# A change to a kernel

A Trainium2 kernel in Tile for eight cores. Each change is traced through the code before it is run; then its result is given, and at the end why.

## The inputs

From the reference program:

~~~python
kernel_name = 'mk_seq_postln_d1_jaxref_r8_56b916'
_drawn_inputs = setup_float32
def setup_float32(seed: int=0):
    np.random.seed(seed)
    _w = jnp.asarray
    def _L0_attn_setup():
        import jax, jax.numpy as jnp
        import numpy as np
        D_MODEL = 256
        N_QUERY = 4
        N_HEAD = 8
        D_HEAD = D_MODEL // (N_QUERY * N_HEAD)
        D_KV = D_HEAD * N_HEAD
        BATCH, SEQ = (2, 256)
        key = jax.random.key(0)
        ks = jax.random.split(key, 5)
        w_scale = 1.0 / np.sqrt(D_MODEL).astype(np.float32)
        x = jax.random.normal(ks[0], (BATCH, SEQ, D_MODEL), jnp.float32)
        Wq = jax.random.normal(ks[1], (D_MODEL, D_MODEL), jnp.float32) * w_scale
        Wk = jax.random.normal(ks[2], (D_KV, D_MODEL), jnp.float32) * w_scale
        Wv = jax.random.normal(ks[3], (D_KV, D_MODEL), jnp.float32) * w_scale
        memory = jax.random.normal(ks[4], (D_KV, D_KV), jnp.float32) * 0.02
        memory_norm = jnp.ones((D_KV, 1), jnp.float32)
        memory_weight = jnp.ones((1,), jnp.float32)
        return dict(x=x, Wq=Wq, Wk=Wk, Wv=Wv, memory=memory, memory_norm=memory_norm, memory_weight=memory_weight)
    _L0_attn_in = _L0_attn_setup()
    def _L0_ffn_setup():
        import jax, jax.numpy as jnp
        import numpy as np
        D_MODEL = 256
        D_EXPERT = 1024
        EPS = 1e-08
        def ternary_quant(w):
            scale = jnp.mean(jnp.abs(w)) + EPS
            q = jnp.clip(jnp.round(w / scale), -1.0, 1.0) * scale
            return w + jax.lax.stop_gradient(q - w)
        key = jax.random.key(0)
        k_x, k_up, k_gate, k_down = jax.random.split(key, 4)
        std_in = 1.0 / np.sqrt(D_MODEL)
        std_exp = 1.0 / np.sqrt(D_EXPERT)
        return {'x': jax.random.normal(k_x, (4, 256, D_MODEL), dtype=jnp.float32), 'W_up': jax.random.normal(k_up, (D_EXPERT, D_MODEL), dtype=jnp.float32) * std_in, 'W_gate': jax.random.normal(k_gate, (D_EXPERT, D_MODEL), dtype=jnp.float32) * std_in, 'W_down': jax.random.normal(k_down, (D_MODEL, D_EXPERT), dtype=jnp.float32) * std_exp}
    _L0_ffn_in = _L0_ffn_setup()
    _d = {'L0_attn_x': _L0_attn_in['x'], 'L0_attn_Wq': _L0_attn_in['Wq'], 'L0_attn_Wk': _L0_attn_in['Wk'], 'L0_attn_Wv': _L0_attn_in['Wv'], 'L0_attn_memory': _L0_attn_in['memory'], 'L0_attn_memory_norm': _L0_attn_in['memory_norm'], 'L0_attn_memory_weight': _L0_attn_in['memory_weight'], 'L0_ffn_W_up': _L0_ffn_in['W_up'], 'L0_ffn_W_gate': _L0_ffn_in['W_gate'], 'L0_ffn_W_down': _L0_ffn_in['W_down']}
    _x0 = _d['L0_attn_x']
    _d['L0_attn_x'] = jax.random.normal(jax.random.fold_in(jax.random.key(0), 1), (2, 1024, 256), dtype=_x0.dtype)
    del _x0
    return _d
def setup_float32(seed=0):
    import zlib
    import numpy as np
    out = dict(_drawn_inputs(seed))
    spreads = {'L0_attn_memory_norm': (1.0, 0.2)}
    factors = {}
    for name, (base, spread) in spreads.items():
        noise = np.random.default_rng([zlib.crc32(name.encode()), seed]).standard_normal(out[name].shape)
        drawn = base * np.exp(spread * noise) if base else spread * noise
        out[name] = jnp.asarray(drawn.astype(out[name].dtype))
    for name, factor in factors.items():
        out[name] = (out[name] * factor).astype(out[name].dtype)
    return out
def setup_inputs():
    return {k: jnp.asarray(v).astype(jnp.bfloat16) for k, v in setup_float32(0).items()}
~~~

## The kernel

This version passes the check below.

~~~python
import concourse.bass as bass
import concourse.tile as tile
from concourse import mybir
from concourse.libnrt import (
    PhysicalAddress,
    get_dma_mask_from_physical,
    logical_to_physical_core_id,
)
from concourse.masks import make_identity
FP32 = mybir.dt.float32
BF16 = mybir.dt.bfloat16
I32 = mybir.dt.int32
ALU = mybir.AluOpType
AF = mybir.ActivationFunctionType
AX = mybir.AxisListType
ENG = mybir.EngineType
NH, NQ, DH, D, T, E = 8, 4, 8, 256, 1024, 1024
SCALE = float(DH) ** -0.5
def input_shard_spec():
    return {"L0_attn_x": ("core_a", None, None)}
def compute(nc, tc, ins, ytiles, cp, wp, ppool, ps_s, ps_o, ps_m):
    x = ins["L0_attn_x"]
    wq, wk, wv = ins["L0_attn_Wq"], ins["L0_attn_Wk"], ins["L0_attn_Wv"]
    mem, mnorm, mweight = ins["L0_attn_memory"], ins["L0_attn_memory_norm"], ins["L0_attn_memory_weight"]
    wup, wgate, wdown = ins["L0_ffn_W_up"], ins["L0_ffn_W_gate"], ins["L0_ffn_W_down"]
    V, S, P, G, SP = nc.vector, nc.scalar, nc.tensor, nc.gpsimd, nc.sync
    xs = cp.tile([128, 4, 2, D], BF16, name="xs")
    wqs = cp.tile([128, 2, D], BF16, name="wqs")
    wks = cp.tile([64, D], BF16, name="wks")
    wvs = cp.tile([64, D], BF16, name="wvs")
    mem2b = cp.tile([128, 2, 65], BF16, name="mem2b")
    mw = cp.tile([128, 1], BF16, name="mw")
    ident = cp.tile([128, 128], BF16, name="ident")
    wqp = cp.tile([128, 2, NQ, 2, 128], BF16, name="wqp")
    wkp = cp.tile([128, 2, 2, 128], BF16, name="wkp")
    va = cp.tile([128, 8, NH, DH + 1], BF16, name="va")
    ones = cp.tile([128, 128], FP32, name="ones")
    wut = cp.tile([128, 2, E], BF16, name="wut")
    wgt = cp.tile([128, 2, E], BF16, name="wgt")
    wdt = cp.tile([128, 8, D], BF16, name="wdt")
    S.dma_start(out=wqs[:], in_=wq[:, :].rearrange("(o p) d -> p o d", p=128))
    S.dma_start(out=wks[:], in_=wk[:, :])
    S.preload_act_table(AF.Exp)
    V.memset(wqp[:].bitcast(I32), 0)
    make_identity(nc, ident[:])
    G.memset(wkp[:], 0.0)
    G.dma_start(out=wvs[:], in_=wv[:, :])
    G.memset(va[:, :, :, DH : DH + 1], 1.0)
    G.memset(ones[:], 1.0)
    G.dma_start(out=mw[:], in_=mweight[None, :].to_broadcast([128, 1]))
    mem2 = cp.tile([128, 2, 65], FP32, name="mem2")
    G.memset(mem2b[:], 0.0)
    for o in range(2):
        G.dma_start(out=mem2b[o * 64 : o * 64 + 64, o, 0:64], in_=mem[:, :])
        G.dma_start(out=mem2b[o * 64 : o * 64 + 64, o, 64:65], in_=mnorm[:, :])
    G.tensor_copy(mem2[:], mem2b[:])
    j = SP.partition_id() & 3
    for c in range(4):
        off = ((j + c) & 3) * 256
        SP.dma_start(
            out=xs[:, c, :, :],
            in_=x[0, bass.ds(off, 256), :].rearrange("(t p) d -> p t d", p=128),
        )
    SP.dma_start_transpose(out=wut[:], in_=wup[:, :])
    SP.dma_start_transpose(out=wgt[:], in_=wgate[:, :])
    SP.dma_start_transpose(out=wdt[:], in_=wdown[:, :])
    wvt = cp.tile([128, 2, 64], BF16, name="wvt")
    xt = cp.tile([128, 8, 2, 128], BF16, name="xt")
    kp = cp.tile([128, 2, T], BF16, name="kp")
    qp = cp.tile([128, 2, 2, NQ, 128], BF16, name="qp")
    h0 = ps_s.tile([128, 1536], FP32, name="h0", tag="s")
    h1 = ps_s.tile([128, 1536], FP32, name="h1", tag="s")
    ho = ps_o.tile([128, 512], FP32, name="ho", tag="o")
    hs = (h0, h1)
    wqT = [h[:, 0:128].bitcast(BF16) for h in hs]
    xT = [h[:, 512:640].bitcast(BF16).rearrange("p (dh t) -> p dh t", dh=2) for h in hs]
    q0 = [h[:, 1024:1280] for h in hs]
    k0 = h0[:, 128:384]
    wkT = ho[:, 0:64].bitcast(BF16).rearrange("p (dh q) -> p dh q", dh=2)
    for dh in range(2):
        for o in range(2):
            P.transpose(
                wqT[dh][:, o * 128 : (o + 1) * 128], wqs[:, o, dh * 128 : (dh + 1) * 128], ident[:]
            )
    wqp_v = wqp[:].rearrange("p dh q g (r i) -> p dh (q g r) i", r=4)
    V.tensor_copy(wqp_v[:, 0, :, 0:8], wqT[0].rearrange("p (n i) -> p n i", i=8))
    S.copy(wqp_v[:, 1, :, 0:8], wqT[1].rearrange("p (n i) -> p n i", i=8))
    wqc = cp.tile([128, 2, D], BF16, name="wqc")
    G.tensor_copy(wqc[:].rearrange("p dh (n i) -> p dh n i", i=8), wqp_v[:, :, :, 0:8])
    for dh in range(2):
        P.transpose(wkT[:, dh, :], wks[:, dh * 128 : (dh + 1) * 128], ident[0:64, 0:64])
    V.tensor_copy(
        wkp[:].rearrange("p dh g (r i) -> p (dh g r) i", r=4)[:, :, 0:8],
        wkT.rearrange("p dh (n i) -> p (dh n) i", i=8),
    )
    def x_transpose(dst, c, t):
        for dh in range(2):
            P.transpose(dst[:, dh, :], xs[:, c, t, dh * 128 : (dh + 1) * 128], ident[:])
    def k_proj(dst, g, lo, n):
        for dh in range(2):
            P.matmul(
                dst.rearrange("p (t s) -> p t s", t=n),
                wkp[:, dh, g, :],
                xt[:, lo : lo + n, dh, :],
                start=dh == 0,
                stop=dh == 1,
            )
    def q_proj(dst, g, b, qs=range(NQ)):
        for k, q in enumerate(qs):
            for dh in range(2):
                P.matmul(
                    dst[:, k * 128 : (k + 1) * 128],
                    wqp[:, dh, q, g, :],
                    xt[:, b, dh, :],
                    start=dh == 0,
                    stop=dh == 1,
                )
    def v_proj(dst, c):
        for t in range(2):
            for dh in range(2):
                P.matmul(
                    dst[:, t * 64 : (t + 1) * 64],
                    xt[:, c * 2 + t, dh, :],
                    wvt[:, dh, :],
                    start=dh == 0,
                    stop=dh == 1,
                )
    def v_evac(src, c):
        V.tensor_copy(
            va[:, 2 * c : 2 * c + 2, :, 0:8], src.rearrange("p (t h i) -> p t h i", t=2, h=NH)
        )
    x_transpose(xT[0], 0, 0)
    x_transpose(xT[1], 0, 1)
    S.copy(xt[:, 0], xT[0])
    V.tensor_copy(xt[:, 1], xT[1])
    k_proj(k0[:, 0:128], 0, 0, 1)
    q_proj(q0[0], 0, 0, (0, 1))
    V.tensor_copy(kp[:, 0, 0:128], k0[:, 0:128])
    q_proj(q0[1], 0, 0, (2, 3))
    k_proj(k0[:, 128:256], 0, 1, 1)
    S.copy(qp[:, 0, 0, 0:2, :], q0[0].rearrange("p (q s) -> p q s", q=2))
    V.tensor_copy(qp[:, 0, 0, 2:4, :], q0[1].rearrange("p (q s) -> p q s", q=2))
    V.tensor_copy(kp[:, 0, 128:256], k0[:, 128:256])
    order = [
        (t, h) for c in range(4) for g in range(2) for t in (2 * c, 2 * c + 1) for h in range(4 * g, 4 * g + 4)
    ]
    units = [(0, t, h) for t, h in order] + [(1, t, h) for t in range(8) for h in range(NH)]
    groups = [units[u : u + 3] for u in range(0, len(units), 3)]
    NG = len(groups)
    sc, pts, ops = {}, {}, {}
    def scores(i):
        sc[i] = ps_s.tile([128, 1536], FP32, name="sps", tag="s")
        for k, (b, t, h) in enumerate(groups[i]):
            g, r = h // 4, h % 4
            P.matmul(
                sc[i][:, k * 512 : (k + 1) * 512],
                kp[32 * r : 32 * r + 32, g, t * 128 : (t + 1) * 128],
                qp[32 * r : 32 * r + 32, g, b, :, :],
                start=True,
                stop=True,
            )
    def expo(i):
        n = len(groups[i]) * 512
        pts[i] = ppool.tile([128, 1536], BF16, name="pt")
        S.activation(pts[i][:, 0:n], sc[i][:, 0:n], AF.Exp, scale=SCALE)
    def pv(i):
        for k, (b, t, h) in enumerate(groups[i]):
            first = b not in ops
            if first:
                ops[b] = ps_o.tile([128, 512], FP32, name="ops", tag="o")
            for q in range(NQ):
                o = (q * NH + h) * (DH + 1)
                P.matmul(
                    ops[b][:, o : o + DH + 1],
                    pts[i][:, k * 512 + q * 128 : k * 512 + (q + 1) * 128],
                    va[:, t, h, :],
                    start=first and q == 0,
                    stop=t == 7,
                    skip_group_check=True,
                )
    scores(0)
    m = ps_m.tile([128, 512], FP32, name="m", tag="m")
    k_proj(m[:, 0:256], 1, 0, 2)
    V.tensor_copy(kp[:, 1, 0:256], m[:, 0:256])
    scores(1)
    for n, pool in ((0, ps_o), (1, ps_m)):
        q1 = pool.tile([128, 512], FP32, name="q1", tag="o" if n == 0 else "m")
        q_proj(q1, 1, 0, (2 * n, 2 * n + 1))
        V.tensor_copy(
            qp[:, 1, 0, 2 * n : 2 * n + 2, :], q1[:, 0:256].rearrange("p (q s) -> p q s", q=2)
        )
    def values0():
        mm = ps_m.tile([128, 512], FP32, name="m", tag="m")
        wvT = mm[:, 384:448].bitcast(BF16).rearrange("p (dh q) -> p dh q", dh=2)
        for dh in range(2):
            P.transpose(wvT[:, dh, :], wvs[:, dh * 128 : (dh + 1) * 128], ident[0:64, 0:64])
        V.tensor_copy(wvt[:], wvT)
        v_proj(mm[:, 256:384], 0)
        v_evac(mm[:, 256:384], 0)
    slots = {i: [] for i in range(NG)}
    def xchunk(c, vc):
        mm = ps_m.tile([128, 512], FP32, name="m", tag="m")
        if c is not None:
            xTc = mm[:, 0:256].bitcast(BF16).rearrange("p (t dh s) -> p t dh s", t=2, dh=2)
            for t in range(2):
                x_transpose(xTc[:, t], c, t)
            V.tensor_copy(xt[:, 2 * c : 2 * c + 2], xTc)
        if vc is not None:
            v_proj(mm[:, 256:384], vc)
            v_evac(mm[:, 256:384], vc)
    def kchunk(c, g):
        mm = ps_m.tile([128, 512], FP32, name="m", tag="m")
        k_proj(mm[:, 0:256], g, 2 * c, 2)
        V.tensor_copy(kp[:, g, c * 256 : (c + 1) * 256], mm[:, 0:256])
    for s0, c, vc in ((0, 1, None), (4, 2, 1), (8, 3, 2), (11, None, 3)):
        slots[s0].append(lambda c=c, vc=vc: xchunk(c, vc))
        if c is not None:
            slots[s0 + 1].append(lambda c=c: kchunk(c, 0))
            slots[s0 + 2].append(lambda c=c: kchunk(c, 1))
    def qb(g):
        mm = ps_m.tile([128, 512], FP32, name="m", tag="m")
        q_proj(mm, g, 1)
        V.tensor_copy(qp[:, g, 1, :, :], mm[:].rearrange("p (q s) -> p q s", q=NQ))
    slots[15].append(lambda: qb(0))
    slots[17].append(lambda: qb(1))
    sg = cp.tile([128, 2, 256], FP32, name="sg")
    qe = cp.tile([128, 2, 256], FP32, name="qe")
    base = cp.tile([128, 2, D], FP32, name="base")
    wmix = cp.tile([128, 1], FP32, name="wmix")
    wcmp = cp.tile([128, 1], FP32, name="wcmp")
    held = {}
    def qc():
        mm = ps_m.tile([128, 512], FP32, name="m", tag="m")
        held["qc"] = mm
        for o in range(2):
            for dh in range(2):
                P.matmul(
                    mm[:, o * 256 : (o + 1) * 256].rearrange("p (t s) -> p t s", t=2),
                    wqc[:, dh, o * 128 : (o + 1) * 128],
                    xt[:, 0:2, dh, :],
                    start=dh == 0,
                    stop=dh == 1,
                )
    def elu():
        mm = held["qc"][:].rearrange("p (o s) -> p o s", o=2)
        th = cp.tile([128, 1], FP32, name="th")
        S.activation(th[:], mw[:], AF.Tanh, scale=0.5)
        S.activation(qe[:], mm, AF.Exp)
        V.tensor_scalar(wmix[:], th[:], 0.5, 0.5, ALU.mult, ALU.add)
        V.tensor_scalar(wcmp[:], th[:], -0.5, 0.5, ALU.mult, ALU.add)
        V.tensor_scalar(qe[:], qe[:], 1.0, -1.0, ALU.min, ALU.add)
        V.scalar_tensor_tensor(sg[:], mm, 0.0, qe[:], ALU.max, ALU.add)
    def amem(b):
        mm = ps_m.tile([128, 512], FP32, name="m", tag="m")
        av = mm[:, 0:260].rearrange("p (q f) -> p q f", q=NQ)
        for o in range(2):
            P.matmul(
                mm[:, o * 130 : (o + 1) * 130],
                sg[:, o, b * 128 : (b + 1) * 128],
                mem2[:].rearrange("p o f -> p (o f)"),
                start=True,
                stop=True,
            )
        rd = wp.tile([128, NQ], FP32, name="rd")
        V.reciprocal(rd[:], av[:, :, 64])
        V.tensor_scalar(rd[:], rd[:], wmix[:], None, ALU.mult)
        bv = base[:, b, :].rearrange("p (q f) -> p q f", q=NQ)
        V.tensor_tensor(bv, av[:, :, 0:64], rd[:].unsqueeze(2).to_broadcast([128, NQ, 64]), ALU.mult)
        V.tensor_tensor(base[:, b, :], base[:, b, :], xs[:, 0, b, :], ALU.add)
    slots[12].append(qc)
    slots[14].append(elu)
    slots[18].append(lambda: amem(0))
    slots[20].append(lambda: amem(1))
    red = cp.tile([128, 12], FP32, name="red")
    scl = cp.tile([128, 3], FP32, name="scl")
    thr = cp.tile([128, 3], FP32, name="thr")
    nthr = cp.tile([128, 3], FP32, name="nthr")
    hsu = cp.tile([128, 1], FP32, name="hsu")
    call = cp.tile([128, 1], FP32, name="call")
    wts = (wut, wgt, wdt)
    tu = cp.tile([128, 2, E], BF16, name="tu")
    tg = cp.tile([128, 2, E], BF16, name="tg")
    td = cp.tile([128, 8, D], BF16, name="td")
    terns = (tu, tg, td)
    def flat(t):
        return t[:].rearrange("p a b -> p (a b)")
    def abs_piece(k, i):
        V.tensor_reduce(
            red[:, k * 4 + i : k * 4 + i + 1],
            flat(wts[k])[:, i * 512 : (i + 1) * 512],
            AX.X,
            ALU.add,
            apply_absolute_value=True,
        )
    for n in range(12):
        slots[3 + n].append(lambda n=n: abs_piece(n // 4, n % 4))
    def scales():
        mm = ps_m.tile([128, 512], FP32, name="m", tag="m")
        P.matmul(mm[:, 0:12], ones[:], red[:], start=True, stop=True)
        V.tensor_reduce(scl[:], mm[:, 0:12].rearrange("p (k i) -> p k i", k=3), AX.X, ALU.add)
        V.tensor_scalar(scl[:], scl[:], 1.0 / (D * E), 1e-8, ALU.mult, ALU.add)
        V.tensor_scalar(thr[:], scl[:], 0.5, None, ALU.mult)
        V.tensor_scalar(nthr[:], scl[:], -0.5, None, ALU.mult)
        V.tensor_copy(hsu[:], thr[:, 0:1])
        V.tensor_tensor(call[:], scl[:, 1:2], scl[:, 2:3], ALU.mult)
        V.tensor_tensor(call[:], call[:], hsu[:], ALU.mult)
    def ternary(k, i):
        w = flat(wts[k])[:, i * 1024 : (i + 1) * 1024]
        o = flat(terns[k])[:, i * 1024 : (i + 1) * 1024]
        neg = wp.tile([128, 1024], BF16, name="neg")
        G.tensor_scalar(neg[:], w, nthr[:, k : k + 1], None, ALU.is_lt)
        G.tensor_scalar(o, w, thr[:, k : k + 1], None, ALU.is_gt)
        G.tensor_tensor(o, o, neg[:], ALU.subtract)
    slots[16].append(scales)
    for s0, k, i in ((17, 0, 0), (18, 0, 1), (19, 1, 0), (20, 1, 1), (23, 2, 0), (24, 2, 1)):
        slots[s0].append(lambda k=k, i=i: ternary(k, i))
    def layernorm(dsts, src, tag):
        st = wp.tile([128, 6], FP32, name="st" + tag)
        ag = wp.tile([128, 2], FP32, name="ag" + tag)
        v = wp.tile([128, 1], FP32, name="v" + tag)
        w = wp.tile([128, 1], FP32, name="w" + tag)
        y0 = wp.tile([128, 1], FP32, name="ya" + tag)
        y1 = wp.tile([128, 1], FP32, name="yb" + tag)
        y2 = wp.tile([128, 1], FP32, name="yc" + tag)
        a0 = wp.tile([128, 1], FP32, name="aa" + tag)
        a1 = wp.tile([128, 1], FP32, name="ab" + tag)
        V.bn_stats(st[:], src)
        V.bn_aggr(ag[:], st[:])
        V.tensor_scalar(v[:], ag[:, 1:2], 1e-5, None, ALU.add)
        V.tensor_scalar(
            y0[:].bitcast(I32), v[:].bitcast(I32), -0.5, float(0x5F3759DF), ALU.mult, ALU.add
        )
        V.tensor_scalar(w[:], v[:], 0.0625, None, ALU.mult)
        V.scalar_tensor_tensor(a0[:], y0[:], v[:], y0[:], ALU.mult, ALU.mult)
        V.scalar_tensor_tensor(y1[:], a0[:], -3.0, y0[:], ALU.add, ALU.mult)
        V.scalar_tensor_tensor(a1[:], y1[:], w[:], y1[:], ALU.mult, ALU.mult)
        V.scalar_tensor_tensor(y2[:], a1[:], -0.75, y1[:], ALU.add, ALU.mult)
        for d in dsts:
            V.tensor_scalar(d, src, ag[:, 0:1], y2[:], ALU.subtract, ALU.mult)
    class Tail:
        def __init__(self, b):
            self.b = b
            self.t = {}
            self.dps = None
        def norm1(self):
            rec = wp.tile([128, NQ * NH], FP32, name="rec")
            ov = ops[self.b][:, 0:288].rearrange("p (n e) -> p n e", e=DH + 1)
            V.reciprocal(rec[:], ov[:, :, DH])
            xr = wp.tile([128, D], FP32, name="xr")
            V.scalar_tensor_tensor(
                xr[:].rearrange("p (n i) -> p n i", i=DH),
                ov[:, :, 0:DH],
                wcmp[:],
                rec[:].unsqueeze(2).to_broadcast([128, NQ * NH, DH]),
                ALU.mult,
                ALU.mult,
            )
            V.tensor_tensor(xr[:], xr[:], base[:, self.b, :], ALU.add)
            self.x1 = wp.tile([128, D], FP32, name="x1")
            self.x1b = wp.tile([128, D], BF16, name="x1b")
            layernorm([self.x1b[:], self.x1[:]], xr[:], "a")
        def trans(self):
            tps = ps_m.tile([128, 512], FP32, name="m", tag="m")
            tv = tps[:, 0:128].bitcast(BF16)
            for dh in range(2):
                P.transpose(
                    tv[:, dh * 128 : (dh + 1) * 128], self.x1b[:, dh * 128 : (dh + 1) * 128], ident[:]
                )
            self.x1t = wp.tile([128, 2, 128], BF16, name="x1t")
            V.tensor_copy(self.x1t[:], tv.rearrange("p (a s) -> p a s", a=2))
            self.hid = wp.tile([128, 8, 128], BF16, name="hid")
            return tps
        def up(self, e0, n, u=None, g=None):
            if u is None:
                f = ps_m.tile([128, 512], FP32, name="m", tag="m")
                u, g = f[:, 0 : n * 128], f[:, 256 : 256 + n * 128]
            for dst, w in ((u, tu), (g, tg)):
                for k in range(n):
                    for dh in range(2):
                        P.matmul(
                            dst[:, k * 128 : (k + 1) * 128],
                            w[:, dh, (e0 + k) * 128 : (e0 + k + 1) * 128],
                            self.x1t[:, dh, :],
                            start=dh == 0,
                            stop=dh == 1,
                        )
            self.t[e0] = (n, u, g)
        def act(self, e0):
            n, u, g = self.t[e0]
            t = wp.tile([128, 512], FP32, name="t")
            tv = t[:, 0 : n * 128]
            S.activation(tv, u, AF.Tanh, scale=hsu[:])
            V.scalar_tensor_tensor(tv, tv, 1.0, u, ALU.add, ALU.mult)
            V.tensor_tensor(
                self.hid[:, e0 : e0 + n, :].rearrange("p a s -> p (a s)"), tv, g, ALU.mult
            )
        def down(self, ks):
            if 0 in ks and self.dps is None:
                self.dps = ps_m.tile([128, 512], FP32, name="m", tag="m")
            for k in ks:
                P.matmul(
                    self.dps[:, 0:256], self.hid[:, k, :], td[:, k, :], start=k == 0, stop=k == 7
                )
        def norm2(self):
            z = wp.tile([128, D], FP32, name="z")
            V.scalar_tensor_tensor(
                z[:], self.dps[:, 0:256], call[:], self.x1[:], ALU.mult, ALU.add
            )
            layernorm([ytiles[self.b][:]], z[:], "b")
    ta, tb = Tail(0), Tail(1)
    def warm(n):
        mm = ps_m.tile([128, 512], FP32, name="m", tag="m")
        for _ in range(n):
            P.matmul(mm[:], tu[:, 0, 0:128], tu[:, 0, 0:512], start=True, stop=True)
    for i in (40, 41, 42):
        slots[i].append(lambda: warm(2))
    slots[21].append(ta.norm1)
    slots[25].append(ta.trans)
    for n in range(4):
        slots[26 + 2 * n].append(lambda n=n: ta.up(2 * n, 2))
        slots[28 + 2 * n].insert(0, lambda n=n: ta.act(2 * n))
    slots[36].append(lambda: ta.down(range(0, 4)))
    slots[37].append(lambda: ta.down(range(4, 8)))
    slots[37].append(ta.norm2)
    yield
    for i in range(NG):
        expo(i)
        if i + 2 < NG:
            scores(i + 2)
        if i == 0:
            values0()
        pv(i)
        for f in slots[i]:
            f()
    tb.norm1()
    warm(9)
    fm = tb.trans()
    f0 = ps_s.tile([128, 1536], FP32, name="sps", tag="s")
    f1 = ps_s.tile([128, 1536], FP32, name="sps", tag="s")
    fo = ps_o.tile([128, 512], FP32, name="fo", tag="o")
    banks = [f0[:, 0:256], f0[:, 512:768], f0[:, 1024:1280]]
    banks += [f1[:, 0:256], f1[:, 512:768], f1[:, 1024:1280], fo[:, 0:256], fm[:, 256:512]]
    tb.dps = f0[:, 0:512]
    for n in range(4):
        tb.up(2 * n, 2, banks[2 * n], banks[2 * n + 1])
        tb.act(2 * n)
        if n > 0:
            tb.down((2 * n - 2, 2 * n - 1))
    tb.down((6, 7))
    tb.norm2()
def kernel(tc, ins, outs):
    nc = tc.nc
    out = outs[0]
    with (
        tc.tile_pool(name="const", bufs=1) as cp,
        tc.tile_pool(name="work", bufs=2) as wp,
        tc.tile_pool(name="pp", bufs=3) as ppool,
        tc.tile_pool(name="ps_s", bufs=2, space=bass.MemoryType.PSUM) as ps_s,
        tc.tile_pool(name="ps_o", bufs=1, space=bass.MemoryType.PSUM) as ps_o,
        tc.tile_pool(name="ps_m", bufs=1, space=bass.MemoryType.PSUM) as ps_m,
    ):
        recv = cp.tile([128, 2, 8, D], BF16, name="recv")
        ytiles = [cp.tile([128, D], BF16, name="y%d" % b) for b in range(2)]
        out_v = out[:, :, :].flatten_outer_dims().rearrange("(r b p) d -> p b r d", b=2, p=128)
        with (
            tc.manual_schedule(engines={ENG.PE, ENG.Activation, ENG.DVE, ENG.Pool, ENG.SP}),
        ):
            stages = compute(nc, tc, ins, ytiles, cp, wp, ppool, ps_s, ps_o, ps_m)
            next(stages)
            with tc.collective(replica_groups=[list(range(8))], shared_outs=[recv[:]], sems=2) as cc:
                for _ in stages:
                    pass
                gather(nc, tc, cc, out_v, recv, ytiles)
def gather(nc, tc, cc, out_v, recv, ytiles):
    for arm in tc.SwitchCoreId([ENG.Pool, ENG.SP, ENG.Activation]):
        node = arm.pa.node_id
        rank = arm.logical % 8
        root = logical_to_physical_core_id(arm.logical - rank, node, trn_type="TRN2")
        if rank == 0:
            cc.wait_entry_barrier(synchronizes=[recv[:]])
            for b in range(2):
                nc.scalar.dma_start(out=out_v[:, b, 0, :], in_=ytiles[b][:])
            for b in range(2):
                total = 0
                for rr in range(1, 8):
                    src = logical_to_physical_core_id(arm.logical + rr, node, trn_type="TRN2")
                    total += bin(get_dma_mask_from_physical(src, root)).count("1")
                cc.wait_inc(cc.sems[b], total, acquire=[recv[:, b]])
                nc.sync.dma_start(out=out_v[:, b, 1:8, :], in_=recv[:, b, 1:8, :])
        else:
            me = arm.pa.phys
            pa = PhysicalAddress.from_phys(root, node_id=node)
            for b in range(2):
                cc.remote_dma(
                    recv[:, b, rank, :],
                    ytiles[b][:],
                    remote_sem=cc.sems[b],
                    pid=pa.pnc,
                    routing_id=pa.rid,
                    dma_engine_mask=get_dma_mask_from_physical(me, root),
                )
~~~

## The check

Each version is built for the chip and then run in the instruction-level simulator with its race detector on. The run must end, and the outputs must be finite and agree with the reference within bounds. A version can fail by a data race, a semaphore race, a deadlock, NaN or inf, wrong values, a read of memory that it has not written, or a refusal by the build. The simulator fills memory that was never written with NaN and refuses most reads of bytes that still belong to an earlier tile. Tile gives a tile its slot at its first write; tiles of one tag take their slots in the order in which the code first writes them, while other ready work may be reordered; a deadlock over slots is found when the kernel is built.

## Change 1, to the kernel above

~~~diff
--- before.py
+++ after.py
@@ -189,40 +189,48 @@
         V.tensor_copy(
             qp[:, 1, 0, 2 * n : 2 * n + 2, :], q1[:, 0:256].rearrange("p (q s) -> p q s", q=2)
         )
-    def values0():
-        mm = ps_m.tile([128, 512], FP32, name="m", tag="m")
+    slots = {i: [] for i in range(NG)}
+    def xchunk(c, vc, wv_too=False):
+        mm = ps_m.tile([128, 512], FP32, name="m", tag="m")
+        xTc = mm[:, 0:256].bitcast(BF16).rearrange("p (t dh s) -> p t dh s", t=2, dh=2)
         wvT = mm[:, 384:448].bitcast(BF16).rearrange("p (dh q) -> p dh q", dh=2)
-        for dh in range(2):
-            P.transpose(wvT[:, dh, :], wvs[:, dh * 128 : (dh + 1) * 128], ident[0:64, 0:64])
-        V.tensor_copy(wvt[:], wvT)
-        v_proj(mm[:, 256:384], 0)
-        v_evac(mm[:, 256:384], 0)
-    slots = {i: [] for i in range(NG)}
-    def xchunk(c, vc):
-        mm = ps_m.tile([128, 512], FP32, name="m", tag="m")
+        if vc is not None:
+            v_proj(mm[:, 256:384], vc)
+        if wv_too:
+            for dh in range(2):
+                P.transpose(wvT[:, dh, :], wvs[:, dh * 128 : (dh + 1) * 128], ident[0:64, 0:64])
         if c is not None:
-            xTc = mm[:, 0:256].bitcast(BF16).rearrange("p (t dh s) -> p t dh s", t=2, dh=2)
             for t in range(2):
                 x_transpose(xTc[:, t], c, t)
             V.tensor_copy(xt[:, 2 * c : 2 * c + 2], xTc)
+        if wv_too:
+            V.tensor_copy(wvt[:], wvT)
+        if vc is not None:
+            v_evac(mm[:, 256:384], vc)
+    def kchunk(c, g, vc=None):
+        mm = ps_m.tile([128, 512], FP32, name="m", tag="m")
         if vc is not None:
             v_proj(mm[:, 256:384], vc)
+        k_proj(mm[:, 0:256], g, 2 * c, 2)
+        if vc is not None:
             v_evac(mm[:, 256:384], vc)
-    def kchunk(c, g):
-        mm = ps_m.tile([128, 512], FP32, name="m", tag="m")
-        k_proj(mm[:, 0:256], g, 2 * c, 2)
         V.tensor_copy(kp[:, g, c * 256 : (c + 1) * 256], mm[:, 0:256])
-    for s0, c, vc in ((0, 1, None), (4, 2, 1), (8, 3, 2), (11, None, 3)):
-        slots[s0].append(lambda c=c, vc=vc: xchunk(c, vc))
-        if c is not None:
-            slots[s0 + 1].append(lambda c=c: kchunk(c, 0))
-            slots[s0 + 2].append(lambda c=c: kchunk(c, 1))
+    slots[0].append(lambda: xchunk(1, None, True))
+    slots[1].append(lambda: kchunk(1, 0, 0))
+    slots[2].append(lambda: kchunk(1, 1))
+    slots[4].append(lambda: xchunk(2, 1))
+    slots[5].append(lambda: kchunk(2, 0))
+    slots[6].append(lambda: kchunk(2, 1))
+    slots[8].append(lambda: xchunk(3, 2))
+    slots[9].append(lambda: kchunk(3, 0))
+    slots[10].append(lambda: kchunk(3, 1))
+    slots[11].append(lambda: xchunk(None, 3))
     def qb(g):
         mm = ps_m.tile([128, 512], FP32, name="m", tag="m")
         q_proj(mm, g, 1)
         V.tensor_copy(qp[:, g, 1, :, :], mm[:].rearrange("p (q s) -> p q s", q=NQ))
-    slots[15].append(lambda: qb(0))
-    slots[17].append(lambda: qb(1))
+    slots[3].append(lambda: qb(0))
+    slots[7].append(lambda: qb(1))
     sg = cp.tile([128, 2, 256], FP32, name="sg")
     qe = cp.tile([128, 2, 256], FP32, name="qe")
     base = cp.tile([128, 2, D], FP32, name="base")
@@ -267,10 +275,10 @@
         bv = base[:, b, :].rearrange("p (q f) -> p q f", q=NQ)
         V.tensor_tensor(bv, av[:, :, 0:64], rd[:].unsqueeze(2).to_broadcast([128, NQ, 64]), ALU.mult)
         V.tensor_tensor(base[:, b, :], base[:, b, :], xs[:, 0, b, :], ALU.add)
-    slots[12].append(qc)
-    slots[14].append(elu)
-    slots[18].append(lambda: amem(0))
-    slots[20].append(lambda: amem(1))
+    slots[13].append(qc)
+    slots[15].append(elu)
+    slots[17].append(lambda: amem(0))
+    slots[19].append(lambda: amem(1))
     red = cp.tile([128, 12], FP32, name="red")
     scl = cp.tile([128, 3], FP32, name="scl")
     thr = cp.tile([128, 3], FP32, name="thr")
@@ -293,7 +301,7 @@
             apply_absolute_value=True,
         )
     for n in range(12):
-        slots[3 + n].append(lambda n=n: abs_piece(n // 4, n % 4))
+        slots[n].append(lambda n=n: abs_piece(n // 4, n % 4))
     def scales():
         mm = ps_m.tile([128, 512], FP32, name="m", tag="m")
         P.matmul(mm[:, 0:12], ones[:], red[:], start=True, stop=True)
@@ -305,14 +313,18 @@
         V.tensor_tensor(call[:], scl[:, 1:2], scl[:, 2:3], ALU.mult)
         V.tensor_tensor(call[:], call[:], hsu[:], ALU.mult)
     def ternary(k, i):
-        w = flat(wts[k])[:, i * 1024 : (i + 1) * 1024]
-        o = flat(terns[k])[:, i * 1024 : (i + 1) * 1024]
+        n = wts[k].shape[1] if k < 2 else 4
+        if k < 2:
+            w, o = wts[k][:, :, i * 512 : (i + 1) * 512], terns[k][:, :, i * 512 : (i + 1) * 512]
+        else:
+            w, o = wts[k][:, i * 4 : (i + 1) * 4, :], terns[k][:, i * 4 : (i + 1) * 4, :]
         neg = wp.tile([128, 1024], BF16, name="neg")
-        G.tensor_scalar(neg[:], w, nthr[:, k : k + 1], None, ALU.is_lt)
-        G.tensor_scalar(o, w, thr[:, k : k + 1], None, ALU.is_gt)
-        G.tensor_tensor(o, o, neg[:], ALU.subtract)
-    slots[16].append(scales)
-    for s0, k, i in ((17, 0, 0), (18, 0, 1), (19, 1, 0), (20, 1, 1), (23, 2, 0), (24, 2, 1)):
+        nv = neg[:].rearrange("p (a b) -> p a b", a=n)
+        V.tensor_scalar(nv, w, nthr[:, k : k + 1], None, ALU.is_lt)
+        V.tensor_scalar(o, w, thr[:, k : k + 1], None, ALU.is_gt)
+        V.tensor_tensor(o, o, nv, ALU.subtract)
+    slots[12].append(scales)
+    for s0, k, i in ((13, 0, 0), (14, 1, 0), (16, 0, 1), (18, 1, 1), (24, 2, 0), (27, 2, 1)):
         slots[s0].append(lambda k=k, i=i: ternary(k, i))
     def layernorm(dsts, src, tag):
         st = wp.tile([128, 6], FP32, name="st" + tag)
@@ -384,9 +396,10 @@
                             start=dh == 0,
                             stop=dh == 1,
                         )
-            self.t[e0] = (n, u, g)
-        def act(self, e0):
-            n, u, g = self.t[e0]
+            for k in range(0, n, 2):
+                self.t[e0 + k] = (u[:, k * 128 : (k + 2) * 128], g[:, k * 128 : (k + 2) * 128])
+        def act(self, e0, n=2):
+            u, g = self.t[e0]
             t = wp.tile([128, 512], FP32, name="t")
             tv = t[:, 0 : n * 128]
             S.activation(tv, u, AF.Tanh, scale=hsu[:])
@@ -412,8 +425,6 @@
         mm = ps_m.tile([128, 512], FP32, name="m", tag="m")
         for _ in range(n):
             P.matmul(mm[:], tu[:, 0, 0:128], tu[:, 0, 0:512], start=True, stop=True)
-    for i in (40, 41, 42):
-        slots[i].append(lambda: warm(2))
     slots[21].append(ta.norm1)
     slots[25].append(ta.trans)
     for n in range(4):
@@ -422,31 +433,35 @@
     slots[36].append(lambda: ta.down(range(0, 4)))
     slots[37].append(lambda: ta.down(range(4, 8)))
     slots[37].append(ta.norm2)
+    slots[40].append(lambda: warm(2))
+    slots[41].append(lambda: warm(1))
     yield
     for i in range(NG):
         expo(i)
         if i + 2 < NG:
             scores(i + 2)
-        if i == 0:
-            values0()
-        pv(i)
+        if i < NG - 3:
+            if i > 0:
+                pv(i - 1)
+        elif i == NG - 3:
+            pv(i - 1)
+            pv(i)
+        else:
+            pv(i)
         for f in slots[i]:
             f()
     tb.norm1()
-    warm(9)
-    fm = tb.trans()
+    warm(8)
+    tb.trans()
     f0 = ps_s.tile([128, 1536], FP32, name="sps", tag="s")
     f1 = ps_s.tile([128, 1536], FP32, name="sps", tag="s")
-    fo = ps_o.tile([128, 512], FP32, name="fo", tag="o")
-    banks = [f0[:, 0:256], f0[:, 512:768], f0[:, 1024:1280]]
-    banks += [f1[:, 0:256], f1[:, 512:768], f1[:, 1024:1280], fo[:, 0:256], fm[:, 256:512]]
-    tb.dps = f0[:, 0:512]
-    for n in range(4):
-        tb.up(2 * n, 2, banks[2 * n], banks[2 * n + 1])
-        tb.act(2 * n)
-        if n > 0:
-            tb.down((2 * n - 2, 2 * n - 1))
-    tb.down((6, 7))
+    tb.dps = ps_o.tile([128, 512], FP32, name="fo", tag="o")
+    tb.up(0, 2, f0[:, 0:256], f0[:, 512:768])
+    tb.up(2, 2, f0[:, 1024:1280], f1[:, 0:256])
+    tb.up(4, 4, f1[:, 512:1024], f1[:, 1024:1536])
+    for e0 in range(0, 8, 2):
+        tb.act(e0, 2)
+        tb.down((e0, e0 + 1))
     tb.norm2()
 def kernel(tc, ins, outs):
     nc = tc.nc
@@ -454,7 +469,7 @@
     with (
         tc.tile_pool(name="const", bufs=1) as cp,
         tc.tile_pool(name="work", bufs=2) as wp,
-        tc.tile_pool(name="pp", bufs=3) as ppool,
+        tc.tile_pool(name="pp", bufs=4) as ppool,
         tc.tile_pool(name="ps_s", bufs=2, space=bass.MemoryType.PSUM) as ps_s,
         tc.tile_pool(name="ps_o", bufs=1, space=bass.MemoryType.PSUM) as ps_o,
         tc.tile_pool(name="ps_m", bufs=1, space=bass.MemoryType.PSUM) as ps_m,
~~~

### Trace

1. The hunks, in order.
- `values0` goes. `xchunk` gains `wv_too` and issues `v_proj` before the transposes. `kchunk` gains `vc`. These touch tag "m" (one bank), `wvt`, `xt`, `kp` and `va`.
- The `slots` lines are written out, and `qb` moves from 15 and 17 to 3 and 7 (`qp`, tag "m").
- `qc`, `elu` and `amem` move to 13, 15, 17 and 19. `abs_piece` moves to 0..11 and `scales` to 12.
- `ternary` moves from Pool to Vector, with 3-D views of `wts`, `terns` and `neg`, in new slots.
- `up` and `act` index `self.t` per pair, and `up` accepts n=4.
- `warm` is thinned. The main loop delays `pv` by one group until NG - 3.
- The ending uses `f0`, `f1` and `fo` differently. `pp` has 4 buffers instead of 3.

2. Loop counts. `units` has 64 + 64 = 128 entries, so `groups` has 43: 42 of three and a last one of two. NG = 43. With `if i < NG - 3: if i > 0: pv(i - 1)`, i = 0 issues no `pv`, and i = 1..39 issue pv(0)..pv(38). At i = 40 come pv(39) and pv(40), then pv(41) and pv(42). Every group is issued once, in order.

3. Tag "pt" now has 4 slots. At i = 39, `expo(39)` precedes `pv(38)`, so pts 38 and 39 are live. At i = 40, pts 39 and 40 are live. Four slots cover this. The growth is 1536 × 2 = 3072 bytes per partition. The large constants (`recv` 8 KiB, six ternary or weight tiles of 4 KiB each, `xs`, `wqp`, `xt`, `kp` and `qp` 4 KiB each) leave the total far below the roughly 208 KiB usable.

4. Who writes `va` before `pv` reads it? `pv(i)` takes `va[:, t, h, :]`, nine columns, as the moving operand. Column 8 comes from `G.memset(va[:, :, :, DH : DH + 1], 1.0)`. Columns 0..7 come only from `v_evac`, through `va[:, 2 * c : 2 * c + 2, :, 0:8]`. For t = 0 and 1 that is c = 0.
 - Before the change, `if i == 0: values0()` ran `v_evac(..., 0)` just before `pv(0)`.
 - After it, the only call with vc = 0 is `slots[1].append(lambda: kchunk(1, 0, 0))`.
 - Trip i = 0: `expo(0)`, `scores(2)`, no `pv`, then slot 0 with `xchunk(1, None, True)`. This writes `wvt` and xt[2:4] but no `va`.
 - Trip i = 1: `expo(1)`, `scores(3)`, `pv(0)`, and only then `for f in slots[i]: f()`, which reaches `kchunk(1, 0, 0)`.

5. Which bytes does `pv(0)` read? groups[0] = (0,0,0), (0,0,1), (0,0,2). Its matmuls read va[:, 0, 0..2, 0:9]. Columns 0..7 of those heads have not been written at that point of the program.

6. Could scheduling bring the write forward? The body is under `manual_schedule` over PE, Activation, DVE, Pool and SP. On PE the `v_proj` matmuls of slot 1 come after those of `pv(0)`, and the Trainium skill says MATMULs start and complete in program order. `v_evac` depends on that `v_proj`. Tile also records the later write to `va` as a write after `pv(0)`'s read and makes it wait. The read therefore precedes the write on every schedule.

7. Could `va` hold finite bytes by chance? `va` is a `cp` tile with its own name in a bufs=1 pool, its only earlier write is the memset of column 8, and the simulator fills untouched memory with NaN. The eight value columns per head are unwritten, and the products go into `ops[0]`. Later groups accumulate onto them.

8. Other trips of the same chain. `pv(1)` is issued at i = 2, after slot 1. va for c = 1 is written in slot 4 (`xchunk(2, 1)`). Its first use is unit 16, in group 5, issued at i = 6. c = 2 is written in slot 8 and first used by unit 32 in group 10, issued at i = 11. c = 3 is written in slot 11 and first used by unit 48 in group 16, issued at i = 17. Only c = 0 is late.

9. `norm1` for b = 0. Group 21 is units 63, 64, 65, and unit 63 is (0,7,7). At i = 21 the loop issues `pv(20)` and then slot 21 runs `ta.norm1`, while `pv(21)` waits until i = 22. So `norm1` reads `ops[0]` with head 7 lacking its last 128 keys, in numerator and denominator alike. This second ordering fault gives a finite error: 32 of 256 columns are averaged over 896 keys instead of 1024. Scaled by `wcmp` (about 0.27), the shift is small, so whether it alone exceeds the bounds cannot be settled here.

10. Does that create a slot cycle on "o"? The first write of `ops[1]` follows the last write of `ops[0]` in `pv(21)`, and `norm1` needs only `pv(20)`. No cycle.

11. Does sharing the bank in `xchunk` lose data? `v_proj` finishes at columns 256..383, then transposes write columns 0..255. The Trainium skill's PSUM page says a start clears bits, not data, over the bank, so the finished values stay readable. In `kchunk` the `k_proj` starts likewise follow complete `v_proj` groups. Closed.

12. `qb` in slots 3 and 7 reads xt[:, 1] and `wqp`, both written before the loop. qp b = 1 is first read by `scores(21)`, at i = 19. `qc` at 13 and `elu` at 15 bracket slot 14's `ternary(1, 0)`, which takes no "m" tile, so the single "m" slot is not taken between them. Closed.

13. `ternary` for k < 2 has n = 2 and views of [128, 2, 512]; k = 2 has [128, 4, 256]. Both match 1024 columns of `neg`. `tu` and `tg` are complete by slot 18, before `up` at 26. `td` is complete by slot 27, before `down` at 36. `abs_piece` ends at slot 11 and `scales` follows at 12. Closed.

14. The ending. `up(4, 4, f1[:, 512:1024], f1[:, 1024:1536])` fills two whole banks and stores t[4] and t[6]. The other pairs use distinct banks, and `tb.dps` has the "o" bank after `tb.norm1`. No overlap between open groups. Closed.

15. Weighing. Step 4 is certain on every schedule and is met first, at the first `pv`: a matmul consumes `va` columns that no instruction has written. Step 9 is met much later and may be within bounds. The forecast is a read of never-written SBUF, which the simulator would show through its NaN fill; a report naming only the NaN is the nearest alternative.

Verdict before the run: it reads memory that it has not written, or goes out of bounds (chance of passing: 2 in 100).

### Result

The version read memory that it had not written, or went out of bounds.

~~~text
concourse.bass_interp.WorkerFailure: Worker process crashed during simulation: 1 (exit code 1), 2 (exit code 1), 3 (exit code 1), 4 (exit code 1), 5 (exit code 1), 6 (exit code 1), 7 (exit code 1), 8 (exit code 1)
Worker 1 raised RuntimeError: Attempt to read data for sbuf tensor va_126 (id: 18) accessed memory that's partially uninitialized
(The other workers' errors are in this exception's `raised`, and on stderr.)
~~~

## Trying a fix

Steps 4 to 7 found this fault: tensor `va_126` is `va`, whose columns 0..7 for chunk 0 come from `kchunk(1, 0, 0)` in slot 1, behind `pv(0)`. That call belongs in slot 0. Step 9's slip, `ta.norm1` ahead of `pv(21)`, is mended in slot 22.

~~~diff
--- before.py
+++ after.py
@@ -217,5 +217,5 @@
         V.tensor_copy(kp[:, g, c * 256 : (c + 1) * 256], mm[:, 0:256])
     slots[0].append(lambda: xchunk(1, None, True))
-    slots[1].append(lambda: kchunk(1, 0, 0))
+    slots[0].append(lambda: kchunk(1, 0, 0))
     slots[2].append(lambda: kchunk(1, 1))
     slots[4].append(lambda: xchunk(2, 1))
@@ -426,5 +426,5 @@
         for _ in range(n):
             P.matmul(mm[:], tu[:, 0, 0:128], tu[:, 0, 0:512], start=True, stop=True)
-    slots[21].append(ta.norm1)
+    slots[22].append(ta.norm1)
     slots[25].append(ta.trans)
     for n in range(4):
~~~

Slot 0 now fills `xt` and `wvt` in `xchunk`, then `va` in `kchunk`, one trip before `pv(0)`. `norm1` directly follows `pv(21)`, as in the passing kernel, so the write of `ops[1]` inside `pv(21)` can wait for its reads without a cycle. Slot 22 was empty and `trans` stays at 25. No tile is added. The remaining risk is a hidden fault in the reordered bank sharing or the new ending; both traced clean. Chance of passing: 90 in 100.

The patched version passed the check.

The run confirms that the two moved lines pass together; the patched version was not run on a chip. The `va` order is cured in the code. The patch gives up the spread over trips: slot 0 now holds `xchunk` and `kchunk`, and slot 1 only an `abs_piece`. `norm1` starts a trip later. No run tested the `norm1` line alone, so its need rests on the code. The alternative place for the `va` cure is the loop order of `pv` and the slots.

## Why change 1 failed

The rule comes from the message: the simulator refuses most reads of SBUF bytes that no instruction has written. The message does not name the reader. Only `pv` reads `va`, and `kchunk(1, 0, 0)` has written the columns before `pv(1)`, so by the code it is a matmul of `pv(0)`. In the passing kernel before the change, `values0()` stood directly before `pv(0)`.

The second rule is not from a run: `norm1` may read `ops[0]` only after `pv(21)`, its last accumulation. Before the change, `pv(21)` ran ahead of slot 21.

A chip would be harmed (not run): the code gives columns 0 to 7 of `va` at t = 0 no writer before `pv(0)`, and the Trainium skill's TensorE page keeps matmuls in program order, so leftover SBUF bytes would enter the accumulated sums.

The trace in hindsight. The forecast was right. Steps 4 and 6 decided it, and they hold.

The recount agrees: 43 groups, units 16, 32 and 48 in groups 5, 10 and 16, and unit 63 in group 21. The result settles step 15's doubt about the form of the report: the read itself was refused.

Step 9's second fault was never reached in the failing run, so its size against the bounds stays open. The patched version does not have it: slot 22 runs `ta.norm1` after `pv(21)`.

To carry over. When a consumer is delayed by one loop trip and its producer is moved into a per-trip list, run the first trips by hand and check whether the list executes before or after the consumer within the trip; do the same for the reader of the last accumulation.
